# A change to a kernel

A Trainium2 kernel in Tile for eight cores. Each change is traced through the code before it is run; then its result is given, and at the end why.

## The inputs

From the reference program:

~~~python
kernel_name = 'mk_recurrent_d2_jaxref_r8_f7e1cc'
~~~

The reference program's inputs, by name, type and shape, before any split over the cores:

~~~text
L0_attn_x: bfloat16 [4, 256, 256]
L0_attn_Wq: bfloat16 [256, 256]
L0_attn_Wk: bfloat16 [256, 256]
L0_attn_Wv: bfloat16 [256, 256]
L0_attn_Wo: bfloat16 [256, 256]
L0_ffn_router_weight: bfloat16 [16, 256]
L0_ffn_router_bias: bfloat16 [16]
L0_ffn_gate_up_proj: bfloat16 [16, 256, 512]
L0_ffn_gate_up_proj_bias: bfloat16 [16, 512]
L0_ffn_down_proj: bfloat16 [16, 256, 256]
L0_ffn_down_proj_bias: bfloat16 [16, 256]
L1_attn_Wqk: bfloat16 [256, 256]
L1_attn_bqk: bfloat16 [256]
L1_attn_Wv: bfloat16 [256, 256]
L1_attn_bv: bfloat16 [256]
L1_attn_Wu: bfloat16 [256, 256]
L1_attn_bu: bfloat16 [256]
L1_attn_Wo: bfloat16 [256, 256]
L1_attn_bo: bfloat16 [256]
L1_attn_ln_g: bfloat16 [256]
L1_attn_ln_b: bfloat16 [256]
L1_ffn_router_w: bfloat16 [256, 32]
L1_ffn_w_gate: bfloat16 [32, 256, 96]
L1_ffn_w_up: bfloat16 [32, 256, 96]
L1_ffn_w_down: bfloat16 [32, 96, 256]
L1_ffn_ws_gate: bfloat16 [256, 512]
L1_ffn_ws_up: bfloat16 [256, 512]
L1_ffn_ws_down: bfloat16 [512, 256]
~~~

## The kernel

This version passes the check below.

~~~python
import numpy as np
import ml_dtypes
from concourse import mybir
import concourse.bass as bass
AF = mybir.ActivationFunctionType
AL = mybir.AluOpType
AX = mybir.AxisListType
ET = mybir.EngineType
BF = mybir.dt.bfloat16
F16 = mybir.dt.float16
F32 = mybir.dt.float32
NEG = -1.0e30
SILU_CAP = 11.914 / (1.0 + np.exp(-11.914))
def input_shard_spec():
    return {
        "L0_attn_x": (("core_a", "core_b"), None, None),
        "L0_ffn_gate_up_proj": ("hbm", None, None),
        "L0_ffn_gate_up_proj_bias": ("hbm", None),
        "L0_ffn_down_proj": ("hbm", None, None),
    }
def _tables():
    bf = ml_dtypes.bfloat16
    ident = np.eye(128)
    blk = (np.arange(128)[:, None] // 16 == np.arange(128)[None, :] // 16)
    t16 = np.concatenate([ident, blk], 1).astype(np.float16)
    swap = np.zeros((128, 128))
    e = np.arange(128)
    swap[(e // 16) * 16 + (e % 16 + 8) % 16, e] = 1.0
    ip = np.concatenate([ident, swap], 1).astype(bf)
    i = np.arange(128) % 8
    sign = np.where((np.arange(128) % 16) // 8 == 0, -1.0, 1.0)
    inv = 1.0 / 10000.0 ** (i / 8.0)
    colm = (np.arange(128)[:, None] // 16 % 2 == np.arange(2)[None, :]).astype(np.float64)
    csf = np.zeros((128, 514), np.float32)
    key = np.arange(256)
    ang = inv[:, None] * key[None, :]
    csf[:, 0:256] = np.cos(ang)
    csf[:, 256:512] = np.sin(ang) * sign[:, None]
    csf[:, 512:514] = colm
    msk = np.zeros((2, 128, 4, 128))
    sele = np.zeros((2, 128, 2, 128), np.float16)
    for p in range(2):
        q = 2 * np.arange(64) + p
        m = np.where(key[None, 0:128] <= q[:, None], 0.0, NEG)
        for g in range(4):
            for half in range(2):
                msk[p, 32 * g:32 * g + 32, half] = m[32 * half:32 * half + 32]
                for r in range(32):
                    msk[p, 32 * g + r, 2 + half, [32 * half + r, 64 + 32 * half + r]] = 1.0
                sele[p, 32 * g + 8 * p + 4 * half + g, half, :] = 1.0
    selm = np.zeros((128, 4, 128))
    for g in range(4):
        for j in range(4):
            selm[32 * g + j, j, :] = -1.0
    return t16, ip, csf, msk.astype(bf), sele, selm.astype(bf)
def kernel(tc, ins, outs):
    nc = tc.nc
    V, S, G, T, SP = nc.vector, nc.scalar, nc.gpsimd, nc.tensor, nc.sync
    t16_n, ip_n, csf_n, msk_n, sele_n, selm_n = _tables()
    t16_d = nc.inline_tensor(t16_n, name="t16")
    ip_d = nc.inline_tensor(ip_n, name="ip")
    csf_d = nc.inline_tensor(csf_n, name="csf")
    msk_d = nc.inline_tensor(msk_n, name="msk")
    sele_d = nc.inline_tensor(sele_n, name="sele")
    selm_d = nc.inline_tensor(selm_n, name="selm")
    pid = nc.partition_id()
    par = pid % 2
    rap = (pid + 1) % 2
    pair = (pid // 2) * 2
    mate = pair + rap
    with (
        tc.sbuf_pool(name="sb", bufs=1) as sb,
        tc.sbuf_pool(name="wk", bufs=3) as wk,
        tc.psum_pool(name="ps", bufs=1) as pp,
    ):
        def ps(tag, bufs, dt):
            return pp.tile([128, 512 if dt == F32 else 1024], dt, tag=tag, bufs=bufs, name="p" + tag)
        def pM(dt=F32):
            return ps("M", 7, dt)
        def pZ(dt=F32):
            return ps("Z", 1, dt)
        def st(shape, dt, name):
            return sb.tile(shape, dt, name=name)
        oth_all = st([128, 8, 256], BF, "oth_all")
        kv_all = st([128, 8, 256], BF, "kv_all")
        fin = st([128, 8, 256], BF, "fin")
        xt = st([128, 2, 256], BF, "xt")
        SP.dma_start(out=xt[:], in_=ins["L0_attn_x"][0].rearrange("(s p) d -> p s d", p=128))
        ip = st([128, 256], BF, "ip")
        S.dma_start(out=ip[:], in_=ip_d[:, :])
        idb = ip[:, 0:128]
        def wsq(name, eng=SP):
            t = st([128, 2, 256], BF, "w_" + name)
            eng.dma_start(out=t[:], in_=ins[name][:, :].rearrange("(c p) d -> p c d", p=128))
            return t
        wk_ = wsq("L0_attn_Wk")
        t16 = st([128, 256], F16, "t16")
        S.dma_start(out=t16[:], in_=t16_d[:, :])
        id16 = t16[:, 0:128]
        blk = t16[:, 128:256]
        wq_ = wsq("L0_attn_Wq")
        wr = st([16, 256], BF, "wr")
        S.dma_start(out=wr[:], in_=ins["L0_ffn_router_weight"][:, :])
        gub = st([8, 512], BF, "gub")
        S.dma_start(out=gub[:], in_=ins["L0_ffn_gate_up_proj_bias"][:, :])
        rb = st([128, 16], BF, "rb")
        V.memset(rb[:], 0.0)
        wgu = st([128, 8, 2, 512], BF, "wgu")
        wd = st([128, 8, 2, 256], BF, "wd")
        def ld_g(e):
            SP.dma_start(out=wgu[:, e], in_=ins["L0_ffn_gate_up_proj"][e].rearrange("(c p) f -> p c f", p=128))
        def ld_d(e):
            SP.dma_start(out=wd[:, e], in_=ins["L0_ffn_down_proj"][e].rearrange("(f p) h -> p f h", p=128))
        ld_g(0)
        SP.dma_start(out=rb[0:1, :], in_=ins["L0_ffn_router_bias"][:].unsqueeze(0))
        csf = st([128, 514], F32, "csf")
        SP.dma_start(out=csf[:], in_=csf_d[:, :])
        ld_g(1)
        ld_g(2)
        sele = st([128, 2, 128], F16, "sele")
        SP.dma_start(out=sele[:], in_=sele_d[bass.ds(par, 1), :, :, :].rearrange("a p e f -> p (a e) f"))
        ld_g(3)
        msk = st([128, 4, 128], BF, "msk")
        SP.dma_start(out=msk[:], in_=msk_d[bass.ds(par, 1), :, :, :].rearrange("a p e f -> p (a e) f"))
        ld_g(4)
        ld_g(5)
        wv_ = wsq("L0_attn_Wv")
        ld_d(0)
        ld_d(1)
        ld_g(6)
        ld_d(2)
        ld_d(3)
        ld_g(7)
        selm = st([128, 4, 128], BF, "selm")
        SP.dma_start(out=selm[:], in_=selm_d[:, :, :])
        for e in range(4, 8):
            ld_d(e)
        wo_ = wsq("L0_attn_Wo")
        db = st([16, 256], BF, "db")
        SP.dma_start(out=db[:], in_=ins["L0_ffn_down_proj_bias"][:, :])
        xo = st([128, 256], BF, "xo")
        SP.dma_start(out=xo[:], in_=ins["L0_attn_x"][0, bass.ds(par, 128, step=2), :])
        wqk1 = wsq("L1_attn_Wqk")
        wvu1 = st([128, 2, 512], BF, "wvu1")
        SP.dma_start(out=wvu1[:, :, 0:256], in_=ins["L1_attn_Wv"][:, :].rearrange("(c p) d -> p c d", p=128))
        SP.dma_start(out=wvu1[:, :, 256:512], in_=ins["L1_attn_Wu"][:, :].rearrange("(c p) d -> p c d", p=128))
        brow = st([128, 1024], BF, "brow")
        V.memset(brow[:], 0.0)
        for i, n in enumerate(["L1_attn_bqk", "L1_attn_bv", "L1_attn_bu", "L1_attn_bo"]):
            SP.dma_start(out=brow[0:1, 256 * i:256 * i + 256], in_=ins[n][:].unsqueeze(0))
        wr1 = st([128, 2, 32], BF, "wr1")
        SP.dma_start(out=wr1[:], in_=ins["L1_ffn_router_w"][:, :].rearrange("(c p) d -> p c d", p=128))
        wg1 = st([128, 16, 4, 96], BF, "wg1")
        wu1 = st([128, 16, 4, 96], BF, "wu1")
        wd1 = st([128, 24, 256], BF, "wd1")
        wgr = ins["L1_ffn_w_gate"][:, :, :].rearrange("(k u) (p c) i -> (u p) k (c i)", u=2, c=4)
        wur = ins["L1_ffn_w_up"][:, :, :].rearrange("(k u) (p c) i -> (u p) k (c i)", u=2, c=4)
        wdr = ins["L1_ffn_w_down"][:, :, :].rearrange("e i h -> (e i) h").rearrange("(f p) h -> p f h", p=128)
        wsg = st([128, 2, 512], BF, "wsg")
        wsu = st([128, 2, 512], BF, "wsu")
        lng = st([128, 256], BF, "lng")
        lnb = st([128, 256], BF, "lnb")
        def ld_gu(q):
            ks = slice(4 * q, 4 * q + 4)
            SP.dma_start(out=wg1[:, ks].rearrange("p k c i -> p k (c i)"), in_=wgr[:, ks])
            SP.dma_start(out=wu1[:, ks].rearrange("p k c i -> p k (c i)"), in_=wur[:, ks])
        def ld_dn(q):
            SP.dma_start(out=wd1[:, 6 * q:6 * q + 6], in_=wdr[:, 6 * q:6 * q + 6])
        ld_gu(0)
        SP.dma_start(out=wsg[:], in_=ins["L1_ffn_ws_gate"][:, :].rearrange("(c p) d -> p c d", p=128))
        SP.dma_start(out=wsu[:], in_=ins["L1_ffn_ws_up"][:, :].rearrange("(c p) d -> p c d", p=128))
        ld_gu(1)
        nhalf = st([128, 2], F32, "nhalf")
        G.memset(nhalf[:], -0.5)
        wrm = st([128, 512], BF, "wrm")
        G.memset(wrm[:], 0.0)
        onesb = st([128, 128], BF, "onesb")
        V.memset(onesb[:], 0.0)
        V.memset(onesb[0:1, :], 1.0)
        vv = st([128, 2, 256], F16, "vv")
        one16 = st([128, 32], F16, "one16")
        G.memset(one16[:], 1.0)
        with (
            tc.collective(replica_groups=[list(range(8))], shared_outs=[oth_all[:], kv_all[:], fin[:]], sems=6) as cc,
            tc.manual_schedule(engines={ET.PE, ET.Activation, ET.DVE, ET.SP}),
        ):
            sems = list(cc.sems)
            AG = dict(repeat="R p f -> S p R f")
            def xchg(i, out, in_):
                inc = cc.remote_dma_broadcast_einops(out, in_, remote_sem=sems[i], **AG)
                cc.wait_inc(sems[i], inc, acquire=[out])
            S.preload_act_table_set("silu_and_others")
            def warm(n, w=512):
                p_ = pM()
                for _ in range(n):
                    T.matmul(p_[:, 0:w], wrm[:, 0:128], wrm[:, 0:w], start=True, stop=True)
            warm(5)
            def ln_stats(src, n, name):
                stt_ = st([128, n, 6], F32, name + "s")
                mv = st([128, n, 2], F32, name + "mv")
                rs = st([128, n], F32, name + "rs")
                for t in range(n):
                    V.bn_stats(out=stt_[:, t], in_=src(t))
                for t in range(n):
                    V.bn_aggr(out=mv[:, t], in_=stt_[:, t])
                ve = st([128, n], F32, name + "ve")
                V.tensor_scalar(out=ve[:], in0=mv[:, :, 1], scalar1=1e-5, scalar2=None, op0=AL.add)
                G.tensor_tensor(out=rs[:], in0=ve[:], in1=nhalf[:, 0:n], op=AL.pow)
                return mv, rs
            mv, rs = ln_stats(lambda t: xt[:, t], 2, "ln0")
            xn = st([128, 2, 256], F16, "xn")
            for t in range(2):
                V.tensor_scalar(out=xn[:, t], in0=xt[:, t], scalar1=mv[:, t, 0:1], scalar2=rs[:, t:t + 1],
                                op0=AL.subtract, op1=AL.mult)
            def wT2(w, name):
                t = st([128, 2, 2, 2, 128], BF, name)
                ts = []
                for c in range(2):
                    p_ = pM()
                    for e in range(2):
                        T.matmul(p_[:, 256 * e:256 * e + 256], w[:, e, 128 * c:128 * c + 128], ip[:], start=True, stop=True)
                    ts.append(p_)
                def evac(c, on_act):
                    dst = t[:, c].rearrange("p a b k -> p (a b k)")
                    if on_act:
                        S.copy(dst, ts[c][:])
                    else:
                        V.tensor_copy(dst, ts[c][:])
                return t, evac
            wkT, ev_k = wT2(wk_, "wkT")
            pw = pM(BF)
            for c in range(2):
                T.transpose(pw[:, 16 * c:16 * c + 16], wr[:, 128 * c:128 * c + 128], idb[0:16, 0:16])
            ev_k(0, True)
            wrT = st([128, 2, 16], BF, "wrT")
            xT = st([128, 2, 256], F16, "xT")
            xnT = st([128, 2, 256], F16, "xnT")
            pxs = []
            for c in range(2):
                p_ = pM(F16)
                for t in range(2):
                    T.transpose(p_[:, 128 * t:128 * t + 128], xn[:, t, 128 * c:128 * c + 128], id16)
                pto = p_[:, 0:256].rearrange("p (i u) -> p i u", u=2)
                cp = S.copy if c else V.tensor_copy
                for o in range(2):
                    cp(xT[:, c, 128 * o:128 * o + 128].unsqueeze(2), pto[:, :, bass.ds(par if o == 0 else rap, 1)])
                pxs.append(p_)
            V.tensor_copy(wrT[:], pw[:, 0:32].rearrange("p (c e) -> p c e", c=2))
            for c in range(2):
                S.copy(xnT[:, c], pxs[c][:, 0:256])
            ev_k(1, True)
            wqT, ev_q = wT2(wq_, "wqT")
            def router_t(lg, n, nt, name):
                t8 = st([128, nt, 8], F32, name + "t8")
                for t in range(nt):
                    V.max(out=t8[:, t], in_=lg[:, t])
                nm = st([128, nt], F32, name + "nm")
                V.tensor_scalar(out=nm[:], in0=t8[:, :, 0], scalar1=-0.5, scalar2=None, op0=AL.mult)
                tnh = st([128, nt, n], F32, name + "th")
                for t in range(nt):
                    S.activation(out=tnh[:, t], in_=lg[:, t], func=AF.Tanh, scale=0.5, bias=nm[:, t:t + 1])
                return t8, tnh, st([128, nt, n], F32, name + "om")
            def router_e(tnh, om):
                V.tensor_scalar(out=om[:], in0=tnh[:], scalar1=-1.0, scalar2=1.0, op0=AL.mult, op1=AL.add)
                V.reciprocal(om[:], om[:])
                V.scalar_tensor_tensor(out=tnh[:], in0=tnh[:], scalar=1.0, in1=om[:], op0=AL.add, op1=AL.mult)
            def router_b(lg, t8, ex, n, nt, name, fac=None):
                me = st([128, nt, n], F32, name + "me")
                sm = st([128, nt], F32, name + "sm")
                for t in range(nt):
                    V.scalar_tensor_tensor(out=me[:, t], in0=lg[:, t], scalar=t8[:, t, 3:4], in1=ex[:, t], op0=AL.is_ge,
                                           op1=AL.mult, accum_out=sm[:, t:t + 1])
                rc = st([128, nt], F32, name + "rc")
                V.reciprocal(rc[:], sm[:])
                rep = 4 if n == 16 else 1
                o = st([128, nt, rep, 32], F16 if fac is None else F32, name + "o")
                if rep > 1:
                    G.memset(o[:], 0.0)
                for t in range(nt):
                    V.tensor_scalar(out=o[:, t, :, 0:n], in0=me[:, t].unsqueeze(1).broadcast_to([128, rep, n]),
                                    scalar1=rc[:, t:t + 1], scalar2=fac, op0=AL.mult, op1=AL.bypass if fac is None else AL.mult)
                return o
            lg = pM()
            lgv = lg[:, 0:32].rearrange("p (t e) -> p t e", t=2)
            for t in range(2):
                for c in range(2):
                    T.matmul(lgv[:, t], xT[:, c, 128 * t:128 * t + 128], wrT[:, c], start=(c == 0), stop=False)
                T.matmul(lgv[:, t], onesb[:], rb[:], start=False, stop=True)
            gubv = gub[:].rearrange("e (f k g) -> e f k g", f=2, g=2)
            for f in range(2):
                for g in range(2):
                    T.transpose(pw[:, 32 + 16 * f + 8 * g:40 + 16 * f + 8 * g], gubv[:, f, :, g], idb[0:8, 0:8])
            pgb = pw[:, 32:64].rearrange("p (f g e) -> p e f g", f=2, g=2)
            zz = pZ()
            hss = {}
            scb = st([128, 8, 256], F16, "scb")
            def moe_gu(e):
                pg, pu = pM(), pM()
                for dst, gu in ((pg, 0), (pu, 1)):
                    for f in range(2):
                        for c in range(2):
                            T.matmul(dst[:, 256 * f:256 * f + 256],
                                     wgu[:, e, c, 256 * f:256 * f + 256].rearrange("p (k g) -> p k g", g=2)[:, :, gu],
                                     xT[:, c], start=(c == 0), stop=(c == 1))
                return pg, pu
            gls, u1s = {}, {}
            def pair_tile(d, k, name):
                if k not in d:
                    d[k] = wk.tile([128, 2, 512], F16, name=name, bufs=3)
                return d[k]
            def moe_g(e, pg):
                gl = pair_tile(gls, e // 2, "gl")[:, e % 2]
                for f in range(2):
                    S.activation(out=gl[:, 256 * f:256 * f + 256], in_=pg[:, 256 * f:256 * f + 256], func=AF.Silu,
                                 scale=1.702, bias=gbs[:, e, f:f + 1])
            def moe_u(e, pu, on_act):
                u1 = pair_tile(u1s, e // 2, "u1")[:, e % 2]
                for f in range(2):
                    fs = slice(256 * f, 256 * f + 256)
                    if on_act:
                        S.activation(out=u1[:, fs], in_=pu[:, fs], func=AF.Identity, bias=ub[:, e, f:f + 1])
                    else:
                        V.tensor_scalar(out=u1[:, fs], in0=pu[:, fs], scalar1=ub[:, e, f:f + 1], scalar2=8.0, op0=AL.add, op1=AL.min)
            def moe_h(e0, n, pool_mul):
                es = slice(e0 % 2, e0 % 2 + n)
                u1, gl = u1s[e0 // 2][:, es], gls[e0 // 2][:, es]
                u2 = wk.tile([128, 2, 512], F16, name="u2", bufs=2)[:, 0:n]
                V.tensor_scalar(out=u2, in0=u1, scalar1=8.0, scalar2=-6.0, op0=AL.min, op1=AL.max)
                gm = wk.tile([128, 2, 512], F16, name="gm", bufs=2)[:, 0:n]
                V.tensor_scalar(out=gm, in0=gl, scalar1=float(SILU_CAP), scalar2=None, op0=AL.min)
                h = wk.tile([128, 2, 512], F16, name="h", bufs=3)[:, 0:n]
                V.tensor_tensor(out=h, in0=u2, in1=gm, op=AL.mult)
                if pool_mul is None:
                    return h
                moe_hs(e0, n, h, pool_mul)
            def moe_hs(e0, n, h, pool_mul):
                hs = st([128, n, 2, 256], F16, f"hs{e0}")
                (G if pool_mul else V).tensor_tensor(out=hs[:], in0=h.rearrange("p e (f t) -> p e f t", f=2),
                                                     in1=scb[:, e0:e0 + n].unsqueeze(2).broadcast_to([128, n, 2, 256]), op=AL.mult)
                for k in range(n):
                    hss[e0 + k] = hs[:, k]
            def moe_down(e, o, dst):
                for f in range(2):
                    T.matmul(dst[:, 0:256], hss[e][:, f, 128 * o:128 * o + 128], wd[:, e, f],
                             start=(e == 0 and f == 0), stop=(o == 1 and e == 7 and f == 1))
            cos, sin, colm = csf[:, 0:256], csf[:, 256:512], csf[:, 512:514]
            def proj(w, v, rhs, n, dst):
                for m in range(2):
                    for c in range(2):
                        T.matmul(dst[:, m], w[:, c, m, v], rhs(c), start=(c == 0), stop=(c == 1))
            t8, ex, omt = router_t(lgv, 16, 2, "r0")
            gbs = st([128, 8, 2], F32, "gbs")
            V.tensor_scalar(out=gbs[:], in0=pgb[:, :, :, 0], scalar1=1.702, scalar2=None, op0=AL.mult)
            ub = st([128, 8, 2], F32, "ub")
            V.tensor_scalar(out=ub[:], in0=pgb[:, :, :, 1], scalar1=1.0, scalar2=None, op0=AL.add)
            ev_q(0, False)
            ev_q(1, True)
            router_e(ex, omt)
            gu0 = moe_gu(0)
            ka, kb = pM(), pM()
            kav = ka[:].rearrange("p (m k) -> p m k", m=2)
            kbv = kb[:].rearrange("p (m k) -> p m k", m=2)
            proj(wkT, 0, lambda c: xnT[:, c], 256, kav)
            proj(wkT, 1, lambda c: xnT[:, c], 256, kbv)
            qab = pM()
            qav = qab[:].rearrange("p (v m k) -> p v m k", v=2, m=2)
            for v in range(2):
                proj(wqT, v, lambda c: xT[:, c, 0:128], 128, qav[:, v])
            gu1 = moe_gu(1)
            sc = router_b(lgv, t8, ex, 16, 2, "r0")
            pst = pM(F16)
            for t in range(2):
                T.transpose(pst[:, 128 * t:128 * t + 128], sc[:, t].rearrange("p g e -> p (g e)"), id16)
            kt1 = st([128, 2, 256], F32, "kt1")
            kt2 = st([128, 2, 256], F32, "kt2")
            V.tensor_tensor(out=kt1[:], in0=kav, in1=cos.unsqueeze(1).broadcast_to([128, 2, 256]), op=AL.mult)
            V.tensor_tensor(out=kt2[:], in0=kbv, in1=sin.unsqueeze(1).broadcast_to([128, 2, 256]), op=AL.mult)
            kT = st([128, 2, 256], F16, "kT")
            G.tensor_tensor(out=kT[:], in0=kt1[:], in1=kt2[:], op=AL.add)
            scT = st([128, 256], F16, "scT")
            V.tensor_copy(scT[:], pst[:, 0:256])
            cso = csf[:, 0:512].rearrange("p (v i u) -> p v i u", v=2, u=2)
            qt = st([128, 2, 2, 128], F32, "qt")
            for m in range(2):
                V.tensor_tensor(out=qt[:, :, m].unsqueeze(3), in0=qav[:, :, m].unsqueeze(3),
                                in1=cso[:, :, :, bass.ds(par, 1)], op=AL.mult)
            moe_g(0, gu0[0])
            moe_u(0, gu0[1], True)
            moe_g(1, gu1[0])
            moe_u(1, gu1[1], True)
            qT = st([128, 2, 128], F16, "qT")
            V.tensor_tensor(out=qT[:], in0=qt[:, 0], in1=qt[:, 1], op=AL.add)
            def score_bc(half, n_act):
                ts = [pM() for _ in range(4)]
                for g in range(4):
                    rows = slice(32 * g, 32 * g + 32)
                    T.matmul(ts[g][:, 0:256], sele[rows, half], scT[rows, :], start=True, stop=True)
                for g in range(n_act):
                    S.activation(out=scb[:, 4 * half + g], in_=ts[g][:, 0:256], func=AF.Copy, scale=1.0 / 1.702)
                return ts
            def score_ev(half, ts, gs):
                for g in gs:
                    V.tensor_scalar(out=scb[:, 4 * half + g], in0=ts[g][:, 0:256], scalar1=1.0 / 1.702, scalar2=None, op0=AL.mult)
            qbd = st([128, 2, 2, 2, 64], F16, "qbd")
            for j in range(2):
                V.tensor_scalar(out=qbd[:, :, :, j, :], in0=qT[:].rearrange("p c (s q) -> p s c q", s=2),
                                scalar1=colm[:, j:j + 1], scalar2=None, op0=AL.mult)
            mx = st([128, 128], BF, "mx")
            G.memset(mx[:], 0.0)
            def s_mm(slot, gs):
                nk = 128 * (slot + 1)
                ts = {g: pM() for g in gs}
                for c in range(2):
                    for g in gs:
                        rows = slice(32 * g, 32 * g + 32)
                        T.matmul(ts[g][:, nk * c:nk * c + nk], qbd[rows, slot, c].rearrange("p h q -> p (h q)"), kT[rows, c, 0:nk],
                                 start=(c == 0), stop=False)
                vs = {g: ts[g][:, 0:2 * nk].rearrange("p (c k) -> p c k", c=2) for g in gs}
                for half in range(2):
                    for g in gs:
                        rows = slice(32 * g, 32 * g + 32)
                        T.matmul(vs[g][:, :, nk - 128:nk], msk[rows, 2 + half], msk[rows, half:half + 1].broadcast_to([32, 2, 128]),
                                 start=False, stop=(half == 1))
                return vs
            def s_red(slot, vs, gs=None):
                for g in gs or vs:
                    v = vs[g]
                    V.tensor_reduce(out=mx[:, 32 * g + 2 * slot:32 * g + 2 * slot + 2], in_=v, axis=AX.X, op=AL.max)
            pts = {}
            def st_exp(slot):
                nt = slot + 1
                ts = [pM() for _ in range(4)]
                vs = [t[:, 0:256 * nt].rearrange("p (t c k) -> p t c k", t=nt, c=2) for t in ts]
                for kt in range(nt):
                    for c in range(2):
                        for g in range(4):
                            rows = slice(32 * g, 32 * g + 32)
                            T.matmul(vs[g][:, kt, c], kT[rows, c, 128 * kt:128 * kt + 128],
                                     qbd[rows, slot, c].rearrange("p h q -> p (h q)"), start=(kt == 0 and c == 0), stop=False)
                for c in range(2):
                    for g in range(4):
                        rows = slice(32 * g, 32 * g + 32)
                        T.matmul(vs[g][:, :, c], selm[rows, 2 * slot + c], mT[rows].unsqueeze(1).broadcast_to([32, nt, 128]),
                                 start=False, stop=False)
                for half in range(2):
                    for g in range(4):
                        rows = slice(32 * g, 32 * g + 32)
                        qs = slice(32 * half, 32 * half + 32)
                        T.matmul(vs[g][:, slot].rearrange("p c (h q) -> p (c h) q", q=64)[:, :, qs], msk[rows, half],
                                 msk[rows, 2 + half:3 + half, qs].broadcast_to([32, 4, 32]), start=False, stop=(half == 1))
                for g in range(4):
                    e_ = st([128, nt, 2, 2, 64], F16, f"pt{slot}{g}")
                    S.activation(out=e_[:].rearrange("p t c h q -> p (t c h q)"), in_=ts[g][:, 0:256 * nt], func=AF.Exp, scale=0.25)
                    pts[slot, g] = e_
            gu = moe_gu(2)
            moe_g(2, gu[0])
            moe_u(2, gu[1], True)
            score_bc(0, 4)
            gu = moe_gu(3)
            moe_h(0, 2, True)
            moe_g(3, gu[0])
            moe_u(3, gu[1], True)
            vs = s_mm(0, (0, 1, 2, 3))
            s_red(0, vs)
            gu = moe_gu(4)
            moe_g(4, gu[0])
            moe_u(4, gu[1], True)
            va = s_mm(1, (0, 1))
            moe_h(2, 2, True)
            s_red(1, va)
            vb = s_mm(1, (2, 3))
            s_red(1, vb)
            gu = moe_gu(5)
            moe_g(5, gu[0])
            moe_u(5, gu[1], True)
            wvp = pM()
            for c in range(2):
                for e in range(2):
                    T.matmul(wvp[:, 256 * c + 128 * e:256 * c + 128 * e + 128], wv_[:, e, 128 * c:128 * c + 128], idb, start=True, stop=True)
            wvT = st([128, 2, 256], BF, "wvT")
            S.copy(wvT[:].rearrange("p c e -> p (c e)"), wvp[:])
            moe_down(0, 1, zz)
            moe_down(1, 1, zz)
            gu = moe_gu(6)
            moe_g(6, gu[0])
            moe_u(6, gu[1], True)
            ts = score_bc(1, 1)
            score_ev(1, ts, (1,))
            pm = pM(BF)
            T.transpose(pm[:, 0:128], mx[:], idb)
            moe_h(4, 2, True)
            mT = st([128, 128], BF, "mT")
            V.tensor_copy(mT[:], pm[:, 0:128])
            score_ev(1, ts, (2, 3))
            gu = moe_gu(7)
            moe_g(7, gu[0])
            moe_u(7, gu[1], False)
            h6 = moe_h(6, 1, None)
            h7 = moe_h(7, 1, None)
            moe_hs(6, 1, h6, True)
            moe_hs(7, 1, h7, False)
            moe_down(2, 1, zz)
            moe_down(3, 1, zz)
            S.preload_act_table_set("natural_log_exp_and_others")
            st_exp(0)
            zown = pM()
            def own(a, b):
                for e in range(a, b):
                    moe_down(e, 0, zown)
            own(0, 4)
            st_exp(1)
            moe_down(4, 1, zz)
            moe_down(5, 1, zz)
            pv_ = pM()
            for t in range(2):
                for c in range(2):
                    T.matmul(pv_[:, 256 * t:256 * t + 256], xnT[:, c, 128 * t:128 * t + 128], wvT[:, c], start=(c == 0), stop=(c == 1))
            moe_down(6, 1, zz)
            moe_down(7, 1, zz)
            oth = st([128, 256], BF, "oth")
            V.tensor_copy(oth[:], zz[:, 0:256])
            xchg(0, oth_all[:], oth[:])
            V.tensor_copy(vv[:].rearrange("p t d -> p (t d)"), pv_[:])
            V.memset(wg1[:, 8, 0, 0:1], 0.0)
            ot = st([128, 2, 2, 2, 64], F16, "ot")
            def attn_mm(s_, lhs):
                dst = pM()
                for kt in range(s_ + 1):
                    for c in range(2):
                        for g in range(4):
                            T.matmul(dst[32 * g:32 * g + 32, 128 * c:128 * c + 128], lhs(kt, 128 * c + 32 * g),
                                     pts[s_, g][:, kt, c].rearrange("p h q -> p (h q)"),
                                     start=(kt == 0 and c == 0), stop=(kt == s_ and c == 1))
                return dst
            def attn_s(s_):
                return attn_mm(s_, lambda kt, f: one16[:])
            def attn_o(s_):
                return attn_mm(s_, lambda kt, f: vv[:, kt, f:f + 32])
            sms = [st([128, 256], F32, f"sms{s_}") for s_ in range(2)]
            def attn_ln(s_, asum):
                S.activation(out=sms[s_][:], in_=asum[:, 0:256], func=AF.Ln)
            def attn_rc(s_):
                S.activation(out=sms[s_][:], in_=sms[s_][:], func=AF.Exp, scale=-1.0)
            def attn_norm(s_, av):
                av4 = av[:, 0:256].rearrange("p (c h q) -> p c h q", c=2, h=2)
                sm4 = sms[s_][:].rearrange("p (c h q) -> p c h q", c=2, h=2)
                for j in range(2):
                    V.scalar_tensor_tensor(out=ot[:, :, j, s_, :], in0=av4[:, :, j], scalar=colm[:, j:j + 1], in1=sm4[:, :, j],
                                           op0=AL.mult, op1=AL.mult)
            wop = pM()
            for c in range(2):
                for e in range(2):
                    T.matmul(wop[:, 256 * c + 128 * e:256 * c + 128 * e + 128], wo_[:, e, 128 * c:128 * c + 128], idb, start=True, stop=True)
            as0 = attn_s(0)
            as1 = attn_s(1)
            attn_ln(0, as0)
            attn_rc(0)
            attn_ln(1, as1)
            attn_rc(1)
            own(4, 6)
            av0 = attn_o(0)
            av1 = attn_o(1)
            woT = st([128, 2, 256], BF, "woT")
            V.tensor_copy(woT[:].rearrange("p c e -> p (c e)"), wop[:])
            attn_norm(0, av0)
            attn_norm(1, av1)
            own(6, 8)
            T.matmul(zown[:, 0:256], scT[0:16, 0:128], db[:], start=False, stop=True)
            sps = pM()
            for i in range(4):
                j, c = i // 2, i % 2
                T.matmul(sps[:, 0:256], ot[:, c, j].rearrange("p s q -> p (s q)"), woT[:, c], start=(i == 0), stop=(i == 3))
            warm(6)
            pq, pvu = pM(), pM()
            T.matmul(pq[:, 0:256], onesb[:], brow[:, 0:256], start=True, stop=False)
            T.matmul(pvu[:], onesb[:], brow[:, 256:768], start=True, stop=False)
            zs = st([128, 1, 256], F32, "zs")
            V.tensor_tensor(out=zs[:], in0=zown[:, 0:256].unsqueeze(1), in1=oth_all[:, bass.ds(mate, 1), :], op=AL.add)
            th = st([128, 256], F32, "th")
            S.activation(out=th[:], in_=zs[:, 0], func=AF.Tanh, scale=0.5)
            w_ = st([128, 256], F32, "w_")
            V.tensor_tensor(out=w_[:], in0=zs[:, 0], in1=sps[:, 0:256], op=AL.mult)
            y = st([128, 256], F32, "y")
            V.scalar_tensor_tensor(out=y[:], in0=th[:], scalar=1.0, in1=w_[:], op0=AL.add, op1=AL.mult)
            x1 = st([128, 256], F32, "x1")
            xs = st([128, 1], F32, "xs")
            V.scalar_tensor_tensor(out=x1[:], in0=y[:], scalar=0.5, in1=xo[:], op0=AL.mult, op1=AL.add, accum_out=xs[:])
            ld_gu(2)
            ld_dn(0)
            ld_dn(1)
            ld_gu(3)
            ld_dn(2)
            wsd = st([128, 4, 256], BF, "wsd")
            SP.dma_start(out=wsd[:], in_=ins["L1_ffn_ws_down"][:, :].rearrange("(c p) d -> p c d", p=128))
            SP.dma_start(out=lng[:], in_=ins["L1_attn_ln_g"][:].unsqueeze(0).broadcast_to([128, 256]))
            SP.dma_start(out=lnb[:], in_=ins["L1_attn_ln_b"][:].unsqueeze(0).broadcast_to([128, 256]))
            wo1 = wsq("L1_attn_Wo")
            ld_dn(3)
            xc = st([128, 256], BF, "xc")
            V.scalar_tensor_tensor(out=xc[:], in0=xs[:].broadcast_to([128, 256]), scalar=-1.0 / 256, in1=x1[:], op0=AL.mult, op1=AL.add)
            px4 = pM(BF)
            xc4 = xc[:].rearrange("t (p c) -> t c p", c=4)
            for c in range(4):
                for u in range(2):
                    T.transpose(px4[64 * u:64 * u + 64, 128 * c:128 * c + 128], xc4[:, c, :], idb)
            x4 = [st([128, 2, 128], BF, f"x4{i}") for i in range(2)]
            st1 = st([128, 6], F32, "ln1s")
            V.bn_stats(out=st1[:], in_=x1[:])
            S.copy(x4[0][:].rearrange("p c q -> p (c q)"), px4[:, 0:256])
            S.copy(x4[1][:].rearrange("p c q -> p (c q)"), px4[:, 256:512])
            mv1 = st([128, 2], F32, "ln1mv")
            V.bn_aggr(out=mv1[:], in_=st1[:])
            ve1 = st([128, 1], F32, "ln1ve")
            V.tensor_scalar(out=ve1[:], in0=mv1[:, 1:2], scalar1=1e-5, scalar2=None, op0=AL.add)
            rs1 = st([128, 1], F32, "ln1rs")
            G.tensor_tensor(out=rs1[:], in0=ve1[:], in1=nhalf[:, 0:1], op=AL.pow)
            rsh = st([128, 1], F32, "ln1rh")
            G.tensor_scalar(out=rsh[:], in0=rs1[:], scalar1=0.5, scalar2=None, op0=AL.mult)
            xn1 = st([128, 256], F16, "xn1")
            V.tensor_scalar(out=xn1[:], in0=x1[:], scalar1=mv1[:, 0:1], scalar2=rs1[:, 0:1], op0=AL.subtract, op1=AL.mult)
            def m1_half(q, w):
                a, b = pM(), pM()
                for c in range(4):
                    for u, dst in ((0, a), (1, b)):
                        T.matmul(dst[:, 0:384].rearrange("p (k i) -> p k i", i=96), x4[c // 2][64 * u:64 * u + 64, c % 2],
                                 w[64 * u:64 * u + 64, 4 * q:4 * q + 4, c], start=(c == 0), stop=(c == 3))
                return a, b
            def m1_gu(q):
                return {"g": m1_half(q, wg1), "u": m1_half(q, wu1)}
            def m1_silu(t, us=(0, 1)):
                sg_ = []
                for u in us:
                    sgl = wk.tile([128, 384], BF, name="sgl", bufs=4)
                    S.activation(out=sgl[:], in_=t["g"][u][:, 0:384], func=AF.Silu, scale=rs1[:, 0:1])
                    sg_.append(sgl)
                return sg_
            g0 = {"g": m1_half(0, wg1)}
            th0 = []
            for u in range(2):
                t_ = (kt1, kt2)[u][:].rearrange("p m k -> p (m k)")[:, 0:384]
                S.activation(out=t_, in_=g0["g"][u][:, 0:384], func=AF.Tanh, scale=rsh[:, 0:1])
                th0.append(t_)
            px = pM(F16)
            for c in range(2):
                T.transpose(px[:, 128 * c:128 * c + 128], xn1[:, 128 * c:128 * c + 128], id16)
            mine1 = st([128, 2, 128], F16, "mine1")
            V.tensor_copy(mine1[:].rearrange("p c q -> p (c q)"), px[:, 0:256])
            g0["u"] = m1_half(0, wu1)
            for c in range(2):
                T.matmul(pq[:, 0:256], mine1[:, c], wqk1[:, c], start=False, stop=(c == 1))
            for c in range(2):
                T.matmul(pq[:, 256:288], mine1[:, c], wr1[:, c], start=(c == 0), stop=(c == 1))
            lg1 = pq[:, 256:288]
            for c in range(2):
                T.matmul(pvu[:], mine1[:, c], wvu1[:, c], start=False, stop=(c == 1))
            def m1_h(t, sg_, us=(0, 1)):
                hs_ = []
                for u in us:
                    h_ = wk.tile([128, 384], BF, name="h_", bufs=4)
                    V.tensor_tensor(out=h_[:], in0=sg_[u][:], in1=t["u"][u][:, 0:384], op=AL.mult)
                    hs_.append(h_)
                return hs_
            for u in range(2):
                V.scalar_tensor_tensor(out=th0[u], in0=th0[u], scalar=1.0, in1=g0["g"][u][:, 0:384], op0=AL.add, op1=AL.mult)
            t81 = st([128, 8], F32, "r1t8")
            V.max(out=t81[:], in_=lg1)
            eq = st([128, 256], F32, "eq")
            S.activation(out=eq[:], in_=pq[:, 0:256], func=AF.Exp)
            nm1 = st([128, 1], F32, "r1nm")
            V.tensor_scalar(out=nm1[:], in0=t81[:, 0:1], scalar1=-1.0, scalar2=None, op0=AL.mult)
            ex1 = st([128, 32], F32, "r1ex")
            S.activation(out=ex1[:], in_=lg1, func=AF.Exp, bias=nm1[:, 0:1])
            S.preload_act_table_set("silu_and_others")
            hs0 = [wk.tile([128, 384], BF, name="h_", bufs=4) for _ in range(2)]
            def h0(u):
                V.scalar_tensor_tensor(out=hs0[u][:], in0=th0[u], scalar=rsh[:, 0:1], in1=g0["u"][u][:, 0:384], op0=AL.mult, op1=AL.mult)
            h0(0)
            me1 = st([128, 32], F32, "r1me")
            sm1 = st([128, 1], F32, "r1sm")
            V.scalar_tensor_tensor(out=me1[:], in0=lg1, scalar=t81[:, 3:4], in1=ex1[:], op0=AL.is_ge, op1=AL.mult, accum_out=sm1[:])
            V.tensor_scalar(out=eq[:], in0=eq[:], scalar1=1.0, scalar2=-1.0, op0=AL.min, op1=AL.add)
            V.reciprocal(sm1[:], sm1[:])
            qk = st([128, 256], BF, "qk")
            V.scalar_tensor_tensor(out=qk[:], in0=pq[:, 0:256], scalar=0.0, in1=eq[:], op0=AL.max, op1=AL.add)
            cmb = st([128, 32], F32, "cmb")
            V.tensor_scalar(out=cmb[:], in0=me1[:], scalar1=sm1[:, 0:1], scalar2=rs1[:, 0:1], op0=AL.mult, op1=AL.mult)
            h0(1)
            vu = st([128, 512], BF, "vu")
            hw = st([128, 32, 96], BF, "hw")
            hT = st([128, 24, 128], BF, "hT")
            z1 = pZ()
            def m1_el(q, t, pool):
                m1_hw(q, m1_h(t, m1_silu(t)), pool)
            def m1_hw(q, hs_, pool):
                for u in range(2):
                    es = slice(8 * q + u, 8 * q + 8, 2)
                    (G if pool or u == 0 else V).tensor_tensor(out=hw[:, es], in0=hs_[u][:].rearrange("p (k i) -> p k i", i=96),
                                                     in1=cmb[:, es].unsqueeze(2).broadcast_to([128, 4, 96]), op=AL.mult)
            hwf = hw[:].rearrange("p e i -> p (e i)")
            def m1_tr(q, engs=(V, S)):
                for k, eng in enumerate(engs):
                    f0 = 6 * q + 3 * k
                    p_ = pM(BF)
                    for i in range(3):
                        T.transpose(p_[:, 128 * i:128 * i + 128], hwf[:, 128 * (f0 + i):128 * (f0 + i) + 128], idb)
                    dst = hT[:, f0:f0 + 3].rearrange("p f t -> p (f t)")
                    if eng is S:
                        S.copy(dst, p_[:, 0:384])
                    else:
                        V.tensor_copy(dst, p_[:, 0:384])
            def m1_down(f0, n):
                for f in range(f0, f0 + n):
                    T.matmul(z1[:, 0:256], hT[:, f], wd1[:, f], start=(f == 0), stop=(f == 23))
            g1_ = m1_gu(1)
            sg1 = m1_silu(g1_, (0,))
            S.activation(out=vu[:], in_=pvu[:], func=AF.Silu)
            sg1 += m1_silu(g1_, (1,))
            m1_hw(0, hs0, False)
            sg, su = pM(), pM()
            for dst, w in ((sg, wsg), (su, wsu)):
                for f in range(4):
                    for c in range(2):
                        T.matmul(dst[:, 128 * f:128 * f + 128], w[:, c, 128 * f:128 * f + 128], mine1[:, c], start=(c == 0), stop=(c == 1))
            sgs = st([128, 512], F32, "sgs")
            S.activation(out=sgs[:], in_=sg[:], func=AF.Silu)
            hs1 = m1_h(g1_, sg1, (0,))
            pkv = pM()
            for c in range(2):
                T.matmul(pkv[:, 128 * c:128 * c + 128], qk[:, 128 * c:128 * c + 128], vu[:, 128 * c:128 * c + 128], start=True, stop=True)
            kvm = st([128, 2, 128], BF, "kvm")
            V.tensor_tensor(out=kvm[:], in0=pkv[:, 0:256].rearrange("p (c k) -> p c k", c=2),
                            in1=blk.unsqueeze(1).broadcast_to([128, 2, 128]), op=AL.mult)
            xchg(1, kv_all[:], kvm[:].rearrange("p c q -> p (c q)"))
            hs1 += m1_h(g1_, sg1, (1,))
            m1_hw(1, hs1, True)
            pq1 = pM(BF)
            for c in range(2):
                T.transpose(pq1[:, 128 * c:128 * c + 128], qk[:, 128 * c:128 * c + 128], idb)
            qT1 = st([128, 2, 128], BF, "qT1")
            V.tensor_copy(qT1[:].rearrange("p c q -> p (c q)"), pq1[:, 0:256])
            m1_tr(0)
            hsh = st([128, 4, 128], BF, "hsh")
            V.tensor_tensor(out=hsh[:].rearrange("p f q -> p (f q)"), in0=sgs[:], in1=su[:], op=AL.mult)
            g2_ = m1_gu(2)
            m1_down(0, 6)
            m1_el(2, g2_, True)
            po = pM()
            for c in range(2):
                for i in range(2):
                    T.matmul(po[:, 128 * c:128 * c + 128], qT1[:, c], kv_all[:, bass.ds(pair + i, 1), 128 * c:128 * c + 128],
                             start=(i == 0), stop=(i == 1))
            m1_tr(1)
            mvo, rso = ln_stats(lambda t: po[:, 0:256], 1, "lno")
            gu_ = st([128, 256], BF, "gu_")
            V.tensor_tensor(out=gu_[:], in0=vu[:, 256:512], in1=lng[:], op=AL.mult)
            bu_ = st([128, 256], BF, "bu_")
            V.tensor_tensor(out=bu_[:], in0=vu[:, 256:512], in1=lnb[:], op=AL.mult)
            g3_ = m1_gu(3)
            on1 = st([128, 256], BF, "on1")
            V.tensor_scalar(out=on1[:], in0=po[:, 0:256], scalar1=mvo[:, 0, 0:1], scalar2=rso[:, 0:1], op0=AL.subtract, op1=AL.mult)
            m1_el(3, g3_, False)
            m1_tr(2, (S, S))
            o1a = st([128, 256], BF, "o1a")
            V.tensor_tensor(out=o1a[:], in0=on1[:], in1=gu_[:], op=AL.mult)
            m1_down(6, 6)
            for f in range(4):
                T.matmul(z1[:, 0:256], hsh[:, f], wsd[:, f], start=False, stop=False)
            m1_down(12, 3)
            o1 = st([128, 256], BF, "o1")
            V.tensor_tensor(out=o1[:], in0=o1a[:], in1=bu_[:], op=AL.add)
            m1_tr(3)
            po1 = pM(BF)
            for c in range(2):
                T.transpose(po1[:, 128 * c:128 * c + 128], o1[:, 128 * c:128 * c + 128], idb)
            o1T = st([128, 2, 128], BF, "o1T")
            V.tensor_copy(o1T[:].rearrange("p c q -> p (c q)"), po1[:, 0:256])
            m1_down(15, 9)
            ps1 = pM()
            for c in range(2):
                T.matmul(ps1[:, 0:256], o1T[:, c], wo1[:, c], start=(c == 0), stop=False)
            T.matmul(ps1[:, 0:256], onesb[:], brow[:, 768:1024], start=False, stop=True)
            g1 = st([128, 256], F32, "g1")
            S.activation(out=g1[:], in_=z1[:, 0:256], func=AF.Silu)
            y1 = st([128, 256], F32, "y1")
            V.tensor_tensor(out=y1[:], in0=g1[:], in1=ps1[:, 0:256], op=AL.mult)
            ob = st([128, 256], BF, "ob")
            V.tensor_tensor(out=ob[:], in0=y1[:], in1=x1[:], op=AL.add)
            for hh in range(4):
                xchg(2 + hh, fin[32 * hh:32 * hh + 32], ob[32 * hh:32 * hh + 32])
            ov = outs[0][:, :, :].rearrange("b (p u) d -> p b (u d)", u=2)
            fv = fin[:].rearrange("p (b u) d -> p b (u d)", u=2)
            for hh in range(4):
                hs_ = slice(32 * hh, 32 * hh + 32)
                (SP, S)[hh % 2].dma_start(out=ov[hs_], in_=fv[hs_])
~~~

## The check

Each version is built for the chip and then run in the instruction-level simulator with its race detector on. The run must end, and the outputs must be finite and agree with the reference within bounds. A version can fail by a data race, a semaphore race, a deadlock, NaN or inf, wrong values, a read of memory that it has not written, or a refusal by the build. The simulator fills memory that was never written with NaN and refuses most reads of bytes that still belong to an earlier tile. Tile gives a tile its slot at its first write; tiles of one tag take their slots in the order in which the code first writes them, while other ready work may be reordered; a deadlock over slots is found when the kernel is built.

## Change 1, to the kernel above

~~~diff
--- before.py
+++ after.py
@@ -47,7 +47,7 @@
                 msk[p, 32 * g:32 * g + 32, half] = m[32 * half:32 * half + 32]
                 for r in range(32):
                     msk[p, 32 * g + r, 2 + half, [32 * half + r, 64 + 32 * half + r]] = 1.0
-                sele[p, 32 * g + 8 * p + 4 * half + g, half, :] = 1.0
+                sele[p, 32 * g + 8 * p + 2 * g + half, half, :] = 1.0
     selm = np.zeros((128, 4, 128))
     for g in range(4):
         for j in range(4):
@@ -390,17 +390,19 @@
             moe_u(1, gu1[1], True)
             qT = st([128, 2, 128], F16, "qT")
             V.tensor_tensor(out=qT[:], in0=qt[:, 0], in1=qt[:, 1], op=AL.add)
-            def score_bc(half, n_act):
-                ts = [pM() for _ in range(4)]
-                for g in range(4):
-                    rows = slice(32 * g, 32 * g + 32)
-                    T.matmul(ts[g][:, 0:256], sele[rows, half], scT[rows, :], start=True, stop=True)
-                for g in range(n_act):
-                    S.activation(out=scb[:, 4 * half + g], in_=ts[g][:, 0:256], func=AF.Copy, scale=1.0 / 1.702)
+            def score_bc(half):
+                ts = [pM(), pM()]
+                for j in range(2):
+                    for k in range(2):
+                        rows = slice(64 * half + 32 * k, 64 * half + 32 * k + 32)
+                        T.matmul(ts[k][:, 256 * j:256 * j + 256], sele[rows, j], scT[rows, :], start=True, stop=True)
                 return ts
-            def score_ev(half, ts, gs):
-                for g in gs:
-                    V.tensor_scalar(out=scb[:, 4 * half + g], in0=ts[g][:, 0:256], scalar1=1.0 / 1.702, scalar2=None, op0=AL.mult)
+            def score_ev(half, ts, k, on_act):
+                dst = scb[:, 4 * half + 2 * k:4 * half + 2 * k + 2].rearrange("p e t -> p (e t)")
+                if on_act:
+                    S.activation(out=dst, in_=ts[k][:], func=AF.Copy, scale=1.0 / 1.702)
+                else:
+                    V.tensor_scalar(out=dst, in0=ts[k][:], scalar1=1.0 / 1.702, scalar2=None, op0=AL.mult)
             qbd = st([128, 2, 2, 2, 64], F16, "qbd")
             for j in range(2):
                 V.tensor_scalar(out=qbd[:, :, :, j, :], in0=qT[:].rearrange("p c (s q) -> p s c q", s=2),
@@ -455,7 +457,9 @@
             gu = moe_gu(2)
             moe_g(2, gu[0])
             moe_u(2, gu[1], True)
-            score_bc(0, 4)
+            ts = score_bc(0)
+            score_ev(0, ts, 0, True)
+            score_ev(0, ts, 1, True)
             gu = moe_gu(3)
             moe_h(0, 2, True)
             moe_g(3, gu[0])
@@ -484,14 +488,14 @@
             gu = moe_gu(6)
             moe_g(6, gu[0])
             moe_u(6, gu[1], True)
-            ts = score_bc(1, 1)
-            score_ev(1, ts, (1,))
+            ts = score_bc(1)
+            score_ev(1, ts, 0, True)
             pm = pM(BF)
             T.transpose(pm[:, 0:128], mx[:], idb)
             moe_h(4, 2, True)
             mT = st([128, 128], BF, "mT")
             V.tensor_copy(mT[:], pm[:, 0:128])
-            score_ev(1, ts, (2, 3))
+            score_ev(1, ts, 1, False)
             gu = moe_gu(7)
             moe_g(7, gu[0])
             moe_u(7, gu[1], False)
~~~

### Trace

1. The diff, hunk by hunk.
 - `_tables`: the row of the one in `sele` moves from `8 * p + 4 * half + g` to `8 * p + 2 * g + half` inside row group g. The shape stays (2, 128, 2, 128).
 - `score_bc`/`score_ev`: four `pM()` tiles per half become two. Each tile takes two 256-column results. The evacuations move out of `score_bc` and cover 512 columns into two `scb` slices.
 - First call: two ACT copies replace four.
 - Second call: one ACT copy (k=0) stands before the `pm` transpose, and one DVE `tensor_scalar` (k=1) after the `mT` copy. PSUM tag "M" is touched; no explicit semaphore is.

2. Does each selector row name the right expert? `router_b` with n=16 repeats the 16 scores four times in blocks of 32, and the two transposes give `scT` row 32g+e = score of expert e. A core with parity p owns experts 8p to 8p+7. In `score_bc`, `rows = slice(64 * half + 32 * k, ...)` makes g = 2*half + k, and `sele[rows, j]` picks expert 8p + 2(2*half+k) + j = 8p + 4*half + 2k + j.
 - First trip, half 0, j 0, k 0: rows 0 to 31, expert 8p+0, `ts[0]` columns 0 to 255.
 - Middle trip, half 0, j 1, k 1: rows 32 to 63, expert 8p+3, `ts[1]` columns 256 to 511.
 - Last trip, half 1, j 1, k 1: rows 96 to 127, expert 8p+7, `ts[1]` columns 256 to 511.
 
 `score_ev` writes `ts[k]` to `scb[:, 4 * half + 2 * k:4 * half + 2 * k + 2]`: columns 0 to 255 are local expert 4*half+2k and columns 256 to 511 the next. For half 1, k 1 that is slices 6 and 7. Index and content agree for all eight.

3. Does the selector stay in bounds and in its group? The largest row is 96 + 8 + 6 + 1 = 111. Within a group the largest offset is 15, below the 16 filled scores. The assignment sits in the `for half` loop, so both halves are set for every g. The remaining 16 rows of each group are multiplied by zero and must be finite: `G.memset(o[:], 0.0)` clears them before `V.tensor_scalar` fills `0:n`, so no NaN enters the sum.

4. Two matmuls with `start=True` now share one bank. Does the second damage the first? `ts[0]` is 512 fp32 = 2048 bytes, exactly one bank. The j=0 matmul writes columns 0 to 255; the j=1 matmul clears the bits of the whole bank and writes 256 to 511. The Trainium skill's PSUM page says that such a start clears bits and not data. Each group is a single matmul with `stop=True`, so nothing accumulates on the first half afterwards. The first half's data is still there when the reader comes.

5. Do different row tiles write one bank at once? The PSUM page also states that two TensorE writes from different row tiles into one bank collide, and that is the hazard this packing could have created. The PE order for half 0 is: rows 0–31 to `ts[0]`, rows 32–63 to `ts[1]`, rows 0–31 to `ts[0]`, rows 32–63 to `ts[1]`. `ts[k]` gets only the row tile at 64*half + 32k, for j 0 and j 1 alike. For half 1 the tiles are 64–95 and 96–127, again one per bank. Two live tiles hold distinct banks, because each fills one. The line `T.matmul(ts[k][:, 256 * j:256 * j + 256], ...)`, with the row range depending on k and not on j, closes this.

6. Can a reader meet the PE in a bank? `score_ev(0, ts, 0, True)` reads the whole of `ts[0]`, which both its matmuls wrote, so Tile makes it wait for the later one. While ACT reads `ts[0]`, the PE may still be writing `ts[1]`, another bank. In half 1, ACT reads `ts[0]` and DVE reads `ts[1]`, also different banks. A later tile in either slot comes after the release that its readers grant.

7. Are the `scb` slices written before they are used? `moe_hs` reads `scb[:, e0:e0 + n]`.
 - `moe_h(0, 2, True)` reads 0 and 1, and `moe_h(2, 2, True)` reads 2 and 3. Both stand after the two ACT copies of half 0.
 - `moe_h(4, 2, True)` reads 4 and 5. `score_ev(1, ts, 0, True)` writes both, and stands before it. Slice 5 was formerly DVE's, now ACT's; the semaphore for the ACT to Pool edge comes from Tile.
 - `moe_hs(6, ...)` on Pool and `moe_hs(7, ...)` on DVE read 6 and 7, after `score_ev(1, ts, 1, False)`. For the DVE reader the access is a tracked dependency on the same engine.
 
 Every slice has its writer earlier in the code.

8. Slot pressure and cycles. Tag M has 7 slots. Around half 1 the tiles `gu(6)` (2), `ts` (2) and `pm` (1) make 5 in all, where the old form had 7. `moe_gu(7)` then takes two. `ts[1]` lives until DVE's `score_ev(1, ts, 1, False)` has read it, which stands behind DVE's copy of `pm` to `mT`. That copy needs the PE transpose of `mx`, whose `s_red` writes are earlier on DVE; the transpose needs a slot, and its PE predecessors do not wait for `score_ev(1, ts, 1, ...)`. If `moe_gu(7)` waits for a slot, it waits for tiles older than `gu(6)`, freed by ACT before its `score_ev`, so no cycle forms. Could the long-lived `zown` be met by a changed rotation? Strict rotation of 7 would give `zown`'s slot to `as0` (four `st_exp(1)` tiles, `pv_` and `wop` lie between), independently of this change, while `zown` waits for `own(4, 6)` after it; hence slots are taken as they free. Two fewer tiles per half only reduces the demand.

9. Operand legality. `sele[rows, j]` is [32, 128] and `scT[rows, :]` [32, 256], both F16, starting at partitions 0, 32, 64 and 96. N is 256, within one bank. `dst` is 512 contiguous F16 elements in SBUF; the input is [128, 512] fp32 in PSUM, equal in count. ACT `Copy` with an immediate scale and DVE multiply with an immediate are the forms used before. The name `ts` at kernel level shadows nothing: `wT2`, `s_mm` and `st_exp` bind their own. No old-signature call remains; both `score_bc` and all `score_ev` calls in the printed code carry the new arguments.

10. Weighing. The riskiest new access is the second `start=True` matmul into the bank already holding the first result. The row tile fixed by k alone and the absence of any later accumulation close it. The selector, the `scb` index and the uses agree, and slot demand falls. No fault was found, so the version is expected to pass.

Verdict before the run: it passes the check (chance of passing: 95 in 100).

### Result

The version passed the check.

## Why change 1 passed

A near version failed with a data race:

~~~text
concourse.bass_interp.WorkerRaceCondition: Worker process crashed during simulation: 1 (exit code 1), 2 (exit code 1), 3 (exit code 1), 4 (exit code 1), 5 (exit code 1), 6 (exit code 1), 7 (exit code 1), 8 (exit code 1)
[cut]
~~~

From that version to this one:

~~~diff
--- before.py
+++ after.py
@@ -48,5 +48,5 @@
                 for r in range(32):
                     msk[p, 32 * g + r, 2 + half, [32 * half + r, 64 + 32 * half + r]] = 1.0
-                sele[p, 32 * g + 8 * p + 4 * half + g, half, :] = 1.0
+                sele[p, 32 * g + 8 * p + 2 * g + half, half, :] = 1.0
     selm = np.zeros((128, 4, 128))
     for g in range(4):
@@ -393,7 +393,8 @@
             def score_bc(half):
                 ts = [pM(), pM()]
-                for g in (0, 2, 1, 3):
-                    rows = slice(32 * g, 32 * g + 32)
-                    T.matmul(ts[g // 2][:, 256 * (g % 2):256 * (g % 2) + 256], sele[rows, half], scT[rows, :], start=True, stop=True)
+                for j in range(2):
+                    for k in range(2):
+                        rows = slice(64 * half + 32 * k, 64 * half + 32 * k + 32)
+                        T.matmul(ts[k][:, 256 * j:256 * j + 256], sele[rows, j], scT[rows, :], start=True, stop=True)
                 return ts
             def score_ev(half, ts, k, on_act):
~~~

The place most likely to break is the shared PSUM bank: each `ts[k]` is one 2 KiB bank holding two matmul results. The Trainium skill's PSUM page says that different row tiles may not access one bank at the same time. For two TensorE instructions Tile gives queue order only, which is not enough across row tiles.

Here `rows = slice(64 * half + 32 * k, 64 * half + 32 * k + 32)` depends on `k`, as does the bank `ts[k]`. Both `j` passes into `ts[0]` use partitions 0–31 in half 0, and both into `ts[1]` use 32–63. The moved one in `sele` allows this: row group 2*half+k now carries the selectors of two neighbouring experts.

The near version ran `for g in (0, 2, 1, 3)` into `ts[g // 2]`. Partitions 0–31 and 32–63 both wrote `ts[0]`; 64–95 and 96–127 both wrote `ts[1]`. The alternating order put one matmul between the two writers of a bank but nothing beyond queue order that orders them. Its message reports `WorkerRaceCondition` and is cut before a pair, so the pair is likely g=0 with g=1, or g=2 with g=3. In the kernel before the change each g had a tile, and so a bank, of its own.

On a chip. No chip run of this version is shown, and a pass in the simulator leaves that open.

The trace in hindsight. The forecast was right. Step 5 decided it: it ran the order 0–31, 32–63, 0–31, 32–63 and tied each bank to one row tile, exactly where the near version failed. Steps 2 and 3 hold on recount: last expert 8p+7, largest selector row 111. Step 8's counts for `gu(6)`, `ts` and `pm`, 5 tiles against 7, also hold. The pass settles step 8's doubt about a slot cycle at build and, for the simulator, step 4's doubt about the second `start=True` in a shared bank. No step rested on left-out lines.

To carry over. When small matmuls of one tiling mode that read different 32-partition row groups are packed into fewer PSUM tiles, list (row tile, bank, quadrant) for each one: every bank × quadrant must receive a single row tile unless a wait or an explicit drain stands between two, since queue order on TensorE does not separate two.
